# A change to a kernel

A Trainium2 kernel in raw Bass. Each change is traced through the code before it is run; then its result is given, and at the end why.

## The inputs

From the reference program:

~~~python
kernel_name = 'mk_macaron_d2_jaxref_r4_6ea76e'
~~~

The reference program's inputs, by name, type and shape:

~~~text
L0_attn_x: float32 [8, 1024, 256]
L0_attn_w_qkv: float32 [256, 768]
L0_attn_w_out: float32 [256, 256]
L0_attn_b_out: float32 [256]
L0_ffn_Wr: float32 [256, 8]
L0_ffn_br: float32 [8]
L0_ffn_W_up: float32 [4, 256, 682]
L0_ffn_b_up: float32 [4, 682]
L0_ffn_W_down: float32 [8, 682, 256]
L0_ffn_b_down: float32 [8, 256]
L1_attn_ln_gamma: float32 [256]
L1_attn_ln_beta: float32 [256]
L1_attn_in_proj_w: float32 [1024, 256]
L1_attn_conv_w: float32 [512, 1, 4]
L1_attn_conv_b: float32 [512]
L1_attn_x_proj_w: float32 [96, 512]
L1_attn_dt_proj_w: float32 [512, 64]
L1_attn_dt_proj_b: float32 [512]
L1_attn_A_log: float32 [512, 16]
L1_attn_D: float32 [512]
L1_attn_out_proj_w: float32 [256, 512]
L1_ffn_W_r: float32 [256, 256]
L1_ffn_W_k: float32 [256, 256]
L1_ffn_W_v: float32 [256, 256]
L1_ffn_mu_r: float32 [256]
L1_ffn_mu_k: float32 [256]
~~~

## The kernel

This version passes the check below. Parts that the changes do not touch are left out, as marked.

~~~python
import concourse.bass as bass
from concourse import mybir
from contextlib import ExitStack
fp32 = mybir.dt.float32
bf16 = mybir.dt.bfloat16
fp16 = mybir.dt.float16
i32 = mybir.dt.int32
ACT = mybir.ActivationFunctionType
ALU = mybir.AluOpType
AX = mybir.AxisListType
P = 128
B, L, D = 8, 1024, 256
N_TOK = B * L
LT = L // P
DH = D // P
TILES = N_TOK // P
BANK = 512
# ... lines 18 to 30 left out
        self.eng, self.sem, self.base, self.n = eng, sem, 0, 0
# ... lines 32 to 42 left out
class Pool_:
# ... lines 44 to 50 left out
    def sb(self, name, shape, dt=fp32):
        return self.ctx.enter_context(self.nc.sbuf_tensor(f"{self.stage}_{name}", shape, dt))
    def ps(self, name, shape, dt=fp32):
        return self.ctx.enter_context(self.nc.psum_tensor(f"{self.stage}_{name}", shape, dt))
    def sem(self, name):
        self.all_sems.append(self.nc.alloc_semaphore(f"{self.stage}_{name}"))
        return self.all_sems[-1]
    def sems(self, name, n=2):
        return [self.sem(f"{name}{u}") for u in range(n)]
# ... lines 60 to 66 left out
        ins = dve.bn_aggr(mv[:, t, :], stats[:, t, :])
# ... lines 68 to 73 left out
        ins = dve.tensor_scalar(xn[:, t, :], x[:, t, :], mv[:, t, 0:1], rstd[:, t:t + 1],
                                ALU.subtract, ALU.mult)
# ... lines 76 to 84 left out
def moe(nc, tag, x_in, x_out, xn_dram, Wr, br, Wup, bup, Wdown, bdown, consts, front=None):
# ... lines 86 to 98 left out
def moe_router(nc, tag, x_in, x_out, xn_dram, Wr, br, consts, logit, fixed, front):
    with ExitStack() as ctx:
        a = Pool_(nc, ctx, tag)
        QC = 32
        NX, NO, NN, NPS = 5, 4, 3, 8
        ident = a.sb("ident", [P, P])
# ... lines 105 to 139 left out
        with nc.Block() as block:
# ... lines 141 to 286 left out
            def _(dve):
                def summed(b):
                    dve.wait_ge(xb_ready, b + 1)
                    for k in range(4):
                        dve.wait_ge(o_ready, 4 * b + k + 1)
                        y = xt[b % NX][:, 2 * k:2 * k + 2, :].rearrange("p t d -> p (t d)")
                        dve.tensor_tensor(y, y, bank(b, "o", k)[:, :], ALU.add).then_inc(y_ready, 1)
# ... lines 294 to 530 left out
def moe_ffn(nc, tag, x_out, xn_dram, wup, bu, bu_hi, Wdown, bdown, ident, slots):
# ... lines 532 to 534 left out
    with ExitStack() as ctx:
# ... lines 536 to 560 left out
        with nc.Block() as block:
# ... lines 562 to 572 left out
            def _(pool):
# ... lines 574 to 583 left out
                def add(n):
# ... lines 585 to 628 left out
            def _(dve):
# ... lines 630 to 635 left out
                def scale(n):
# ... lines 637 to 708 left out
NH, HD = 16, 16
# ... lines 710 to 730 left out
def qkv(nc, tag, x_in, qs, ks, vs, Wqkv, consts, group0):
    with ExitStack() as ctx:
        a = Pool_(nc, ctx, tag)
        ident = a.sb("ident", [P, P])
# ... lines 735 to 940 left out
def attention(nc, tag, qs, ks, vs, oT, rdd, consts, group0, next_in, next_tiles):
    with ExitStack() as ctx:
# ... lines 943 to 977 left out
        NU = len(UNITS)
        DIAGS = [n for n, (kt, q0, _) in enumerate(UNITS) if q0 == kt * P]
        FIRSTS, LASTS = (0, 4), (3, NU - 1)
# ... lines 981 to 985 left out
        LAG = 2
# ... lines 987 to 1008 left out
        upto, done, k, work = [], 0, 0, 0
# ... lines 1010 to 1024 left out
        with nc.Block() as block:
# ... lines 1026 to 1130 left out
            def _(act):
# ... lines 1132 to 1136 left out
                for k in range(GROUPS * NU):
# ... lines 1138 to 1141 left out
                    for i, (x, c) in enumerate(SHARES[n]):
                        s = slots_to(k) + i
                        act.wait_ge(e_ready, s + 1)
                        act.activation(wt[k % NW][:, x:x + c, 0:q1 - q0],
                                       psE[s % NE][:, 0:c * (q1 - q0)].rearrange("p (x q) -> p x q", x=c), ACT.Exp,
                                       scale=HD ** -0.5).then_inc(w_ready, 1)
# ... lines 1148 to 1202 left out
            def _(pe):
# ... lines 1204 to 1260 left out
                for k in range(GROUPS * NU):
# ... lines 1262 to 1264 left out
                    early = (k - LAG) % NU not in FIRSTS
# ... lines 1266 to 1276 left out
def channel_mix(nc, tag, x_in, x_out, WrT, WkT, WvT, mu, consts):
    with ExitStack() as ctx:
        a = Pool_(nc, ctx, tag)
        ident = a.sb("ident", [P, P])
# ... lines 1281 to 1284 left out
        NX, NPS = 5, 8
# ... lines 1286 to 1292 left out
        before = a.sb("before", [P, 2, DH, L])
# ... lines 1294 to 1316 left out
        with nc.Block() as block:
# ... lines 1318 to 1354 left out
            def _(act):
# ... lines 1356 to 1367 left out
                def shifted(b, k):
# ... lines 1369 to 1373 left out
                    act.activation(before[:, m, h, :], xT[b % 2][:, h, 0:L], ACT.Copy,
                                   scale=omu[:, m, h:h + 1]).then_inc(before_ready, 1)
# ... lines 1376 to 1411 left out
            def _(dve):
# ... lines 1413 to 1425 left out
                def normed(b, t):
# ... lines 1427 to 1431 left out
                    dve.tensor_scalar(xn[b % 2][:, t, :], xt[b % NX][:, t, :], mv[b % 2][:, t, 0:1],
                                      rstd[b % 2][:, t:t + 1], ALU.subtract, ALU.mult).then_inc(xn_ready, 1)
                def mixed(b):
                    if b >= 2:
                        dve.wait_ge(r_ready, 4 * (b - 1))
                    for k in range(4):
                        m, h = 1 - k // 2, k % 2
                        dve.wait_ge(before_ready, 4 * b + k + 1)
                        dve.scalar_tensor_tensor(mix[b % 2][:, m, h, :], xT[b % 2][:, h, 1:1 + L], mus[:, m, h:h + 1],
                                                 before[:, m, h, :], ALU.mult, ALU.add).then_inc(mix_ready, 1)
# ... lines 1442 to 1444 left out
                dve.tensor_scalar(omu[:, :, :], mus[:, :, :], -1.0, 1.0, ALU.mult, ALU.add).then_inc(omu_ready, 1)
# ... lines 1446 to 1456 left out
                for b in range(B):
# ... lines 1458 to 1462 left out
                    for c in range(4):
# ... lines 1464 to 1467 left out
                        dve.scalar_tensor_tensor(y[:, c, :], bank(b, "v", c)[:, :], 0.5, sg[:, c, :],
                                                 ALU.mult, ALU.mult).then_inc(y_ready, 1)
# ... lines 1470 to 1473 left out
            def _(pe):
# ... lines 1475 to 1497 left out
                for i, (b, kind, k) in enumerate(USES):
# ... lines 1499 to 1503 left out
                    elif kind == "k":
# ... lines 1505 to 1507 left out
                    elif kind == "r":
# ... lines 1509 to 1515 left out
DI, NS, TAPS, DTR = 512, 16, 4, 64
IT_ = DI // P
XR = DTR + 2 * NS
EPS2 = 1e-6
DG = 32
NB = P // DG
NQ = NS // NB
# ... lines 1523 to 1525 left out
def due(n, c):
    if n < TWICE:
        return T_B + 2 + (n * LT + c) * 40 // (TWICE * LT)
    if n < 2 * NB:
        return 56 + c // 4
# ... lines 1531 to 1537 stand in the diff
        slot = early["diag"][:, :, :, :].rearrange("p n c q -> p n (c q)")
        def over(n, parts):
            return slot[:, n:n + parts, :]
        w_in = dlt0[:, 0:2, :].rearrange("p r t -> p (r t)").rearrange("p (h e) -> p h e", h=DH)
# ... lines 1542 to 1550 left out
        NX, NCV, NPS, NDU = 3, 3, 4, 3
# ... lines 1552 to 1556 left out
        mv = [a.sb(f"mv{u}", [P, LT, 2]) for u in range(2)]
        veps, veps2 = a.sb("veps", [P, LT]), a.sb("veps2", [P, LT])
        r1 = a.sb("r1", [P, LT])
# ... lines 1560 to 1571 stand in the diff
        bn_ready, stats_ready, p_step, scales_ready = (a.sem(n) for n in ("bn_ready", "stats_ready", "p_step", "scales_ready"))
        r12_ready, r1_ready = a.sem("r12_ready"), a.sem("r1_ready")
        xm_ready, xr_ready = a.sem("xm_ready"), a.sem("xr_ready")
        t_ready, hT_ready = a.sem("t_ready"), a.sem("hT_ready")
        u_ready, z_ready, xp_ready, dt_ready = (a.sem(n) for n in ("u_ready", "z_ready", "xp_ready", "dt_ready"))
        c0_ready, c_step, cv_ready, uc_ready = (a.sem(n) for n in ("c0_ready", "c_step", "cv_ready", "uc_ready"))
        zs_ready, xd_ready = a.sem("zs_ready"), a.sem("xd_ready")
        ab_ready, ex_ready, ln_ready, pos_ready = (a.sem(n) for n in ("ab_ready", "ex_ready", "ln_ready", "pos_ready"))
# ... lines 1580 to 1590 stand in the diff
            USES += [(b_, k, j) for k, j in (("u", 0), ("u", 1), ("z", 0), ("u", 2), ("z", 1), ("u", 3), ("z", 2), ("z", 3))]
            USES += [(b_ + 1, "t", 0)] if b_ + 1 < B else [(b_, "tb", 0)]
            USES += [(b_, "xp", 0)]
            USES += [(b_ + 1, "t", 1)] if b_ + 1 < B else []
            USES += [(b_, "dt", j) for j in range(IT_)]
        USES += [(B - 1, "tu", 0)]
# ... lines 1597 to 1617 stand in the diff
                def load(b):
                    sp.dma_start(xt[b % NX][:, :, :], rows(x_in, b)).then_inc(x_loaded[b % NX], 16)
                def residual(b):
                    sp.wait_ge(xr_ready, b + 1)
# ... lines 1622 to 1630 stand in the diff
                    sp.dma_start(dst, src).then_inc(consts_loaded, 16)
                load(1)
# ... lines 1633 to 1635 left out
                sp.dma_start(gsum[:, :], consts["gsum"]).then_inc(scan_loaded, 16)
# ... lines 1637 to 1639 left out
                for b in range(B):
                    if b == B - 1:
                        sp.wait_ge(z_ready, IT_ * b)
                        sp.wait_ge(xd_stored, 32 * b)
                        sp.wait_ge(du_stored[0], 16 * len(range(0, IT_ * (b - 1), NDU)))
                        sp.dma_start(b_rows[0:NS, :], bcd[0][0:NS, :]).then_inc(rows_loaded, 16)
                        sp.dma_start(du_rows[:, :], dud[0][0:P, :]).then_inc(du0_loaded, 16)
# ... lines 1647 to 1650 left out
                    for j in range(IT_):
                        if b and j:
                            deltas(b - 1, j - 1)
                        sp.wait_ge(zs_ready, IT_ * b + j + 1)
                        sp.dma_start(zsd[b][j * P:(j + 1) * P, :], zs[j][:, :]).then_inc(zs_stored[j], 16)
                    if 1 <= b < B - 1:
# ... lines 1657 to 1673 stand in the diff
                                sp.dma_start(ct[DG * k:DG * (k + 1), g, :],
                                             bcd[0][n:n + 1, :].to_broadcast([DG, L])).then_inc(ct_loaded, 16)
                for j in range(IT_):
                    deltas(B - 1, j)
                sp.wait_ge(scan_loaded, 32)
                sp.wait_ge(dlt_loaded, 16 * NB)
                sp.wait_ge(ct_loaded, 16 * NB * NQ)
                sp.wait_ge(xr_stored, 16 * B)
                sp.wait_ge(xd_stored, 32 * B)
                for j in range(IT_):
# ... lines 1684 to 1696 stand in the diff
                    if b >= 2:
                        pool.wait_ge(xm_ready, b - 1)
# ... lines 1699 to 1702 left out
                    pool.tensor_scalar(veps2[:, :], v, 1.0 + EPS2, EPS * EPS2, ALU.mult, ALU.add).then_inc(p_step, 1)
                    pool.wait_ge(p_step, 2 * b + 1)
                    pool.tensor_tensor(r12[b % 2][:, :], veps2[:, :], neg_half[:, :], ALU.pow).then_inc(r12_ready, 1)
                    pool.tensor_scalar(veps[:, :], v, EPS, None, ALU.add).then_inc(p_step, 1)
# ... lines 1707 to 1709 left out
                    pool.tensor_scalar(one_r[b % 2][:, :], r1[:, :], 1.0, None, ALU.add).then_inc(scales_ready, 1)
                    pool.tensor_tensor(mr[b % 2][:, :], m, r1[:, :], ALU.mult).then_inc(scales_ready, 1)
                scales(0)
                scales(1)
                for b in range(B):
                    if b:
                        for j in range(IT_):
# ... lines 1717 to 1722 stand in the diff
                    if b >= 2 and h == 0:
                        act.wait_ge(z_ready, IT_ * (b - 1))
                    act.wait_ge(t_ready, DH * b + h + 1)
                    act.activation(hT[b % 2][:, h, :], ps[place(b, "t", h)][:, :], ACT.Identity,
                                   scale=gamma(h), bias=beta(h)).then_inc(hT_ready, 1)
                def tap_last(b, j):
# ... lines 1729 to 1732 left out
                    act.activation(cv[n % NCV][:, :], ps[place(b, "u", j)][:, :], ACT.Identity,
                                   scale=tap(j, TAPS - 1), bias=conv_b(j)).then_inc(c0_ready, 1)
                def silu_u(b, j):
                    n = IT_ * b + j
                    act.wait_ge(cv_ready, n + 1)
                    if b >= 2:
                        act.wait_ge(uc_stored[b % 2], 16 * (b // 2))
                        act.wait_ge(du_ready, IT_ * (b - 2) + j + 1)
                    act.activation(uc[b % 2][:, j, :], cv[n % NCV][:, :], ACT.Silu).then_inc(uc_ready, 1)
                def silu_z(b, j):
                    act.wait_ge(z_ready, IT_ * b + j + 1)
                    if b:
                        act.wait_ge(zs_stored[j], 16 * b)
                    act.activation(zs[j][:, :], ps[place(b, "z", j)][:, :], ACT.Silu).then_inc(zs_ready, 1)
                def x_dbl(b):
                    act.wait_ge(xp_ready, b + 1)
                    if b:
                        act.wait_ge(xd_stored, 32 * b)
# ... lines 1751 to 1753 left out
                def absolute(b, j):
                    act.wait_ge(dt_ready, IT_ * b + j + 1)
                    if b >= 2:
                        act.wait_ge(du_ready, IT_ * (b - 2) + j + 1)
                        act.wait_ge(dl_stored[b % 2], 16 * IT_ * (b // 2))
                    act.activation(dl[b % 2][j][:, :], ps[place(b, "dt", j)][:, :], ACT.Abs, bias=dt_b(j)).then_inc(ab_ready, 1)
                def exponential(b, j):
                    act.wait_ge(ab_ready, IT_ * b + j + 1)
                    act.activation(dl[b % 2][j][:, :], dl[b % 2][j][:, :], ACT.Exp, scale=-1.0).then_inc(ex_ready, 1)
                def logarithm(b, j):
                    act.wait_ge(ex_ready, IT_ * b + j + 1)
                    act.activation(dl[b % 2][j][:, :], dl[b % 2][j][:, :], ACT.Ln, bias=1.0).then_inc(ln_ready, 1)
# ... lines 1766 to 1770 left out
                for b in range(B):
# ... lines 1772 to 1783 left out
                    else:
                        act.wait_ge(b_turned, 1)
                        act.copy(bt0[:, :, :].rearrange("p c n -> p (c n)"),
                                 ps[place(b, "tb", 0)][:, 0:LT * NS]).then_inc(bt_ready, 1)
# ... lines 1788 to 1805 left out
                act.activation(aneg[:, :], aneg[:, :], ACT.Exp).then_inc(aneg_step, 1)
                act.wait_ge(aneg_step, 1)
# ... lines 1808 to 1813 stand in the diff
            def _(dve):
                def stat(b, t):
# ... lines 1816 to 1828 left out
                def normed(b):
# ... lines 1830 to 1833 left out
                    for t in range(LT):
                        ins = dve.tensor_scalar(xm[b % 2][:, t, :], xt[b % NX][:, t, :], mv[b % 2][:, t, 0:1],
                                                r12[b % 2][:, t:t + 1], ALU.subtract, ALU.mult)
# ... lines 1837 to 1845 left out
                def convolved(b, j):
                    n = IT_ * b + j
                    dve.wait_ge(c0_ready, n + 1)
                    for i, k in enumerate(range(TAPS - 2, -1, -1)):
# ... lines 1850 to 1854 left out
                        ins = dve.scalar_tensor_tensor(cv[n % NCV][:, back:], ps[place(b, "u", j)][:, 0:L - back], tap(j, k),
                                                       cv[n % NCV][:, back:], ALU.mult, ALU.add)
                        ins.then_inc(c_step if k else cv_ready, 1)
                def positive(b, j):
                    dve.wait_ge(ab_ready, IT_ * b + j + 1)
                    if b:
                        dve.wait_ge(dl_ready, IT_ * (b - 1) + j + 1)
                    dve.tensor_scalar(pos[j][:, :], ps[place(b, "dt", j)][:, :], dt_b(j), 0.0, ALU.add,
                                      ALU.max).then_inc(pos_ready, 1)
                def diagonals(part):
                    if part[0] == FIRST[0]:
                        dve.wait_ge(bt_ready, 1)
                        dve.wait_ge(xr_stored, 16 * B)
                        dve.wait_ge(t_ready, DH * B)
                    for n, m in part:
                        dve.tensor_tensor(slot[:, n, 0:m * P].rearrange("p (c q) -> p c q", q=P),
                                          ident[:, :].rearrange("p (o d) -> p o d", o=1).to_broadcast([P, m, P]),
                                          bt0[:, 0:m, n:n + 1].to_broadcast([P, m, P]), ALU.mult).then_inc(diag_made, 1)
# ... lines 1873 to 1880 left out
                for j in range(IT_):
                    convolved(0, j)
                    if j == IT_ - 1:
# ... lines 1884 to 1894 stand in the diff
                        for j in range(IT_):
                            convolved(b + 1, j)
                    if b + 3 < B:
# ... lines 1898 to 1907 stand in the diff
                    b, kind, j = use
                    if kind == "u":
                        pe.wait_ge(cv_ready, IT_ * b + j + 1)
                    elif kind == "z":
                        pe.wait_ge(zs_ready, IT_ * b + j + 1)
                    elif kind == "t":
                        pe.wait_ge(hT_ready, DH * b + j + 1)
                    elif kind == "xp":
                        pe.wait_ge(xd_ready, 2 * b + 2)
                    elif kind == "tb":
# ... lines 1918 to 1920 left out
                def turn(dst, b, h):
                    pe.wait_ge(xm_ready, b + 1)
                    for t in range(LT):
                        ins = pe.transpose(dst[:, t * P:(t + 1) * P], xm[b % 2][:, t, h * P:(h + 1) * P], ident[:, :])
# ... lines 1925 to 1946 left out
                for i, (b, kind, j) in enumerate(USES):
# ... lines 1948 to 1952 left out
                    elif kind == "u":
                        project(dst, b, j, u_ready)
                    elif kind == "z":
                        project(dst, b, IT_ + j, z_ready)
                    elif kind == "xp":
                        x_dbl(dst, b)
                    elif kind == "tb":
                        pe.wait_ge(rows_loaded, 16)
                        for c in range(LT):
                            ins = pe.transpose(dst[:, c * NS:(c + 1) * NS], b_rows[0:NS, c * P:(c + 1) * P], ident[0:NS, 0:NS])
                        ins.then_inc(b_turned, 1)
                    elif kind == "tu":
                        pe.wait_ge(du0_loaded, 16)
                        for c in range(LT):
                            ins = pe.transpose(dst[:, c * P:(c + 1) * P], du_rows[:, c * P:(c + 1) * P], ident[:, :])
# ... lines 1968 to 1990 stand in the diff
        dlt_loaded, du_loaded = a.sems("dlt_loaded"), a.sem("du_loaded")
        turned, turn_copied = a.sem("turned"), a.sem("turn_copied")
        diag_ready, zeroed = a.sem("diag_ready"), a.sem("zeroed")
        dA_ready, dB_ready, scanned, weighed = a.sem("dA_ready"), a.sem("dB_ready"), a.sem("scanned"), a.sem("weighed")
        weighed_dve = a.sem("weighed_dve")
        summed, ys_ready, ys_stored, passed = a.sem("summed"), a.sem("ys_ready"), a.sem("ys_stored"), a.sem("passed")
        SCANNED0, WEIGHED0, SUMMED0, YS0 = 4, 10, 2, 1
        BEFORE = 1
        BY_POOL = UPB - len(BY_DVE)
        def pool_count(b, k):
            return WEIGHED0 + BY_POOL * b + k + 1 - sum(d <= k for d in BY_DVE)
        def dve_count(b, k):
            return len(BY_DVE) * b + sum(d <= k for d in BY_DVE)
        def place(n, u):
            return n + NS if u and n < TWICE else n
        BLOCKS = [[(n, c) for n in range(NS) for c in range(NC) if due(n, c) == k] for k in range(2 * UPB)]
# ... lines 2007 to 2024 left out
        with nc.Block() as block:
            @block.sync
            def _(sp):
                sp.sem_inc(du_loaded, 16)
                sp.sem_inc(dlt_loaded[0], 16 * NB)
                for g in range(NQ):
                    sp.sem_inc(ct_loaded[g], 16 * NB)
                def deltas(b, j, k):
                    sp.dma_start(dlt[j % 2][DG * k:DG * (k + 1), :, :],
                                 dd[b][j * P:(j + 1) * P, :].rearrange("(r d) t -> d r t", d=DG)).then_inc(dlt_loaded[j % 2], 16)
                def weights(b, g):
                    for k in range(NB):
                        n = NS + NB * g + k
                        sp.dma_start(ct[DG * k:DG * (k + 1), g, :],
                                     bcd[b][n:n + 1, :].to_broadcast([DG, L])).then_inc(ct_loaded[g], 16)
                def inputs(b, j, count):
                    hold(sp, turned, count, passed)
                    sp.dma_start(du[:, :], dud[b][j * P:(j + 1) * P, :]).then_inc(du_loaded, 16)
                def step(b, u, last):
                    for j in range(IT_):
# ... lines 2045 to 2047 left out
                        if rows_first:
                            hold(sp, turned, TURNS * b + 2, passed)
                            sp.dma_start(du[0:NS, :], bcd[b + 1][0:NS, :]).then_inc(du_loaded, 16)
                        elif more:
                            inputs(b + (j + 1) // IT_, (j + 1) % IT_, TURNS * b + turn_count(j + 1, last))
                        if more:
                            for k in range(NB):
                                if rows_first and k == NB - 1:
                                    inputs(b, 1, TURNS * b + turn_count(1, last))
                                hold(sp, scanned, SCANNED0 + UPB * b + s + 3 * k, passed)
                                deltas(b + (j + 1) // IT_, (j + 1) % IT_, k)
                    if not last:
# ... lines 2060 to 2065 stand in the diff
                act.sem_inc(ys_ready, YS0)
                act.sem_inc(ys_stored, 16)
                act.sem_inc(turn_copied, 2)
                act.sem_inc(diag_ready, sum(c == NC - 1 for n, c in MADE_FIRST))
                def block_(n, c, u):
                    ins = act.activation(diag[:, place(n, u), c, :], ident[:, :], ACT.Copy, scale=bt[u][:, c, n:n + 1])
                    if c == NC - 1:
                        ins.then_inc(diag_ready, 1)
                def out(b, j):
                    s = IT_ * b + j
                    act.wait_ge(summed, SUMMED0 + BEFORE + NQ * (s + 1))
                    act.wait_ge(ys_stored, 16 * (s + 2))
                    act.copy(ys[:, :], psY[:, :]).then_inc(ys_ready, 1)
                    hold(act, ys_ready, YS0 + s + 2, passed)
                    act.dma_start(yd[b + 1][j * P:(j + 1) * P, :], ys[:, :]).then_inc(ys_stored, 16)
                def step(b, u, last):
                    slot = {t: (i + 2) % 3 for i, (kind, t) in enumerate(order(last)) if kind == "turn"}
                    for j in range(IT_):
                        act.wait_ge(dlt_loaded[j % 2], 64 * (2 * b + j // 2 + 1))
                        for q in range(SU):
# ... lines 2086 to 2090 left out
                            else:
                                act.wait_ge(weighed, pool_count(b, was) - BY_POOL * back)
                            act.activation(hs[k % RING][:, :], dlt[j % 2][:, q % NB, :], ACT.Exp,
                                           scale=aneg[:, k:k + 1]).then_inc(dA_ready, 1)
                            t = TURN_AT.get(k - 1)
                            if t in slot:
                                act.wait_ge(turned, TURNS * b + turn_count(t, last) + 1)
                                if t == 0:
                                    act.copy(bt[1 - u][:, :, :].rearrange("p c n -> p (c n)"),
                                             psB[slot[t]][:, 0:NC * NS]).then_inc(turn_copied, 1)
                                    act.wait_ge(turn_copied, TURNS * b + turn_count(t, last) + 1)
                                else:
                                    act.copy(duT[t % 2][:, :, :].rearrange("p c d -> p (c d)"),
                                             psB[slot[t]][:, :]).then_inc(turn_copied, 1)
# ... lines 2105 to 2119 left out
            def _(pe):
                pe.sem_inc(turned, 2)
                pe.sem_inc(summed, SUMMED0)
# ... lines 2123 to 2139 left out
                def sums(b, G):
                    g = G % NQ
                    pe.wait_ge(weighed, pool_count(b, NB * G + NB - 1))
# ... lines 2143 to 2146 left out
                    for c in range(0, L, BANK):
                        for r in range(NB):
                            ins = pe.matmul(psY[DG * r:DG * (r + 1), c:c + BANK], gsum[:, :],
                                            hc[NB * (g % 2) + r][:, c:c + BANK], start=(g == 0), stop=(g == NQ - 1))
                    ins.then_inc(summed, 1)
                def step(b, u, last):
                    uses = order(last)
                    before = order(False)
                    for i, (kind, x) in enumerate(uses):
# ... lines 2156 to 2162 left out
                        if kind == "turn":
                            loads = TURNS * b + turn_count(x, last)
                            if x:
                                hold(pe, du_loaded, 16 * loads, passed)
                                turn_u(s, du)
# ... lines 2168 to 2173 left out
                        if j == 0 and q % NB == 0:
                            pe.wait_ge(diag_ready, NS * b + NB * (q // NB + 1))
                        unit(x, s, u, j)
# ... lines 2177 to 2194 stand in the diff
                    dve.wait_ge(ct_loaded[g], 64 * (b + 1))
                    dve.wait_ge(scanned, SCANNED0 + UPB * b + k + 1)
                    dve.tensor_tensor(hc[NB * (g % 2) + r][:, :], hs[k % RING][:, :], ct[:, g, :], ALU.mult).then_inc(weighed_dve, 1)
                def step(b, u, last):
                    for k in range(UPB):
# ... lines 2200 to 2202 left out
                        dve.tensor_tensor_scan(hs[k % RING][:, :], hs[k % RING][:, :], psB[s][:, :], 0.0, ALU.mult,
                                               ALU.add).then_inc(scanned, 1)
                        if k - 1 in BY_DVE:
                            product(b, k - 1)
# ... lines 2207 to 2217 stand in the diff
                        if k < SU and r == 0:
                            pool.wait_ge(ct_loaded[g], 64 * (b + 1))
                        if r == 0:
                            pool.wait_ge(summed, SUMMED0 + BEFORE + UPB // NB * b + k // NB - 1)
# ... lines 2222 to 2224 left out
                        pool.tensor_tensor(hc[NB * (g % 2) + r][:, :], hs[k % RING][:, :], ct[:, g, :], ALU.mult).then_inc(weighed, 1)
                sequences(pool, step)
def mamba_mix(nc, tag, x_res, yd, ucd, zsd, w_outT, d_vec, x_out, WrT, WkT, WvT, mu, consts):
    with ExitStack() as ctx:
        a = Pool_(nc, ctx, tag)
        ident = a.sb("ident", [P, P])
# ... lines 2231 to 2236 left out
        NX, NPS = 4, 8
        g = [a.sb(f"g{u}", [P, IT_, L]) for u in range(2)]
        uc = [a.sb(f"uc{j}", [P, L]) for j in range(IT_)]
        zs = [a.sb(f"zs{j}", [P, L]) for j in range(IT_)]
# ... lines 2241 to 2247 left out
        before = a.sb("before", [P, 2, DH, L])
# ... lines 2249 to 2257 left out
        g_loaded = [a.sems(f"g_loaded{u}", IT_) for u in range(2)]
        uc_loaded, zs_loaded = a.sems("uc_loaded", IT_), a.sems("zs_loaded", IT_)
        x_loaded, xo_stored = a.sems("x_loaded", NX), a.sems("xo_stored")
# ... lines 2261 to 2278 left out
        with nc.Block() as block:
            @block.sync
            def _(sp):
                def load(b):
# ... lines 2283 to 2287 left out
                    if b:
                        for j in range(IT_):
                            sp.dma_start(g[b % 2][:, j, :], yd[b][j * P:(j + 1) * P, :]).then_inc(g_loaded[b % 2][j], 16)
                    for j in range(IT_):
# ... lines 2292 to 2294 left out
                        else:
                            sp.dma_start(g[0][:, j, :], yd[0][j * P:(j + 1) * P, :]).then_inc(g_loaded[0][j], 16)
                        sp.dma_start(uc[j][:, :], ucd[b][j * P:(j + 1) * P, :]).then_inc(uc_loaded[j], 16)
                        sp.dma_start(zs[j][:, :], zsd[b][j * P:(j + 1) * P, :]).then_inc(zs_loaded[j], 16)
                    sp.dma_start(xt[u][:, :, :], rows(x_res, b)).then_inc(x_loaded[u], 16)
# ... lines 2300 to 2309 left out
            def _(pool):
# ... lines 2311 to 2314 left out
                def gates(b):
                    for j in range(IT_):
                        pool.wait_ge(zs_loaded[j], 16 * (b + 1))
                        pool.wait_ge(skip_ready, IT_ * b + j + 1)
                        pool.tensor_tensor(g[b % 2][:, j, :], g[b % 2][:, j, :], zs[j][:, :], ALU.mult).then_inc(gated, 1)
# ... lines 2320 to 2342 left out
            def _(act):
# ... lines 2344 to 2357 left out
                def shifted(b):
                    act.wait_ge(xT_ready, 4 * (b + 1))
                    for k in range(4):
                        m, h = 1 - k // 2, k % 2
                        act.activation(before[:, m, h, :], xT[:, h, 0:L], ACT.Copy,
                                       scale=omu[:, m, h:h + 1]).then_inc(before_ready, 1)
# ... lines 2364 to 2389 left out
            def _(dve):
# ... lines 2391 to 2397 left out
                def summed(b, k):
                    if k == 0:
                        dve.wait_ge(x_loaded[b % NX], 16 * (b // NX + 1))
                        if b:
                            dve.wait_ge(stats_ready, b)
                    dve.wait_ge(o_ready, 4 * b + k + 1)
                    x = xt[b % NX][:, 2 * k:2 * k + 2, :].rearrange("p t d -> p (t d)")
                    dve.tensor_tensor(x, x, bank(b, "o", k)[:, :], ALU.add).then_inc(sum_ready, 1)
                    dve.wait_ge(sum_ready, 4 * b + k + 1)
                    for t in (2 * k, 2 * k + 1):
                        dve.bn_stats(stats[:, t, :], xt[b % NX][:, t, :]).then_inc(bn_ready, 1)
# ... lines 2409 to 2576 left out
def build(nc, x, out, w, c):
    def dram(name, shape, dt=fp32):
        return nc.dram_tensor(name, shape, dt).ap()
    x1, x3, x4, res = (dram(n, [N_TOK, D]) for n in ("x1", "x3", "x4", "res"))
# ... lines 2581 to 2585 left out
    bcd = dram("bcd", [B, 2 * NS, L])
    dd, dud, ucd, zsd = (dram(n, [B, DI, L]) for n in ("dd", "dud", "ucd", "zsd"))
    yd = dram("yd", [1 + B, DI, L])
# ... lines 2589 to 2604 left out
    channel_mix(nc, "c1", x3, x4, *mixing, c)
    with ExitStack() as ctx:
# ... lines 2607 to 2615 stand in the diff
    import concourse.bacc as bacc
    from concourse.bass_utils import run_bass_kernel_spmd
# ... lines 2618 to 2628 left out
~~~

## The check

Each version is built for the chip and then run in the instruction-level simulator with its race detector on. The run must end, and the outputs must be finite and agree with the reference within bounds. A version can fail by a data race, a semaphore race, a deadlock, NaN or inf, wrong values, a read of memory that it has not written, or a refusal by the build. The simulator fills memory that was never written with NaN and refuses most reads of bytes that still belong to an earlier tile. The race detector takes semaphore waits and drains, with what follows from them, as order. Queue order serves between TensorE's matmuls and transposes, except in the row-tile case below; on another engine it does not order a compute instruction's write after an earlier compute instruction's read, whatever the distance. It also counts as data races, when nothing orders them, two engines on one PSUM bank and 32-partition quadrant, reads included; two matmuls from different row tiles of one tiling mode into one bank and quadrant; and two Pool instructions in which different Q7 cores both read or both write the same 16 partitions, the cores being counted from each operand's start partition. A wait on an engine's compute instruction covers its earlier compute instructions. Most reads of SBUF or PSUM bytes last written under another tensor's name are refused, padding included.

## Change 1, to the kernel above

~~~diff
--- before.py
+++ after.py
@@ -1531,7 +1531,7 @@
     return 59 + ((n - 2 * NB) * LT + c) * 14 // (2 * NB * LT)
 MADE_FIRST = [(n, c) for n in range(NS) for c in range(LT) if due(n, c) < UPB]
 FIRST = [(n, sum(m == n for m, c in MADE_FIRST)) for n in range(NS) if (n, 0) in MADE_FIRST]
-def mamba_inputs(nc, tag, x_in, x_res, dd, dud, bcd, ucd, zsd, w, consts, early):
+def mamba_inputs(nc, tag, x_in, x_res, dd, dud, bcd, ucd, zsd, w, consts, early, tail):
     with ExitStack() as ctx:
         a = Pool_(nc, ctx, tag)
         ident, gsum, aneg, ct, dlt0, duT0, bt0 = (early[n] for n in ("ident", "gsum", "aneg", "ct", "dlt0", "duT0", "bt0"))
@@ -1560,12 +1560,12 @@
         r12, one_r, mr = ([a.sb(f"{n}{u}", [P, LT]) for u in range(2)] for n in ("r12", "one_r", "mr"))
         hT = [over(12 + 2 * u, 2) for u in range(2)]
         cv = [dlt0[:, 2, :], dlt0[:, 3, :], duT0[:, :, :].rearrange("p c d -> p (c d)")]
-        zs = [slot[:, 20 + j, :] for j in range(3)] + [a.sb("zs3", [P, L])]
+        zs = [slot[:, 20 + j, :] for j in range(3)] + [early["hc7"][:, :]]
         uc = [over(16, IT_), a.sb("uc1", [P, IT_, L])]
         xd = a.sb("xd", [P, L])
-        dl = [[ct[:, j, :] for j in range(IT_)], [a.sb(f"dl1_{j}", [P, L]) for j in range(IT_)]]
+        dl = [[ct[:, j, :] for j in range(IT_)], [early["dlt1"][:, j, :] for j in range(IT_)]]
         pos = [a.sb(f"pos{j}", [P, L]) for j in range(IT_)]
-        du = [a.sb(f"du{u}", [P, L]) for u in range(NDU)]
+        du = [early[f"work{u}"][:, :] for u in range(NDU)]
         ps = [a.ps(f"ps{k}", [P, L]) for k in range(NPS)]
         consts_loaded, fills_ready = a.sem("consts_loaded"), a.sem("fills_ready")
         x_loaded, xr_stored = a.sems("x_loaded", NX), a.sem("xr_stored")
@@ -1580,11 +1580,11 @@
         dl_ready, du_ready = a.sem("dl_ready"), a.sem("du_ready")
         dl_last, du_last = a.sem("dl_last"), a.sem("du_last")
         zs_stored, uc_stored, xd_stored = a.sems("zs_stored", IT_), a.sems("uc_stored"), a.sem("xd_stored")
-        dl_stored, du_stored = a.sems("dl_stored"), a.sems("du_stored", NDU)
+        dl_stored, du_stored = tail[0:2], tail[2:5]
         scan_loaded, rows_loaded, du0_loaded = a.sem("scan_loaded"), a.sem("rows_loaded"), a.sem("du0_loaded")
         dlt_loaded, ct_loaded, aneg_step = a.sem("dlt_loaded"), a.sem("ct_loaded"), a.sem("aneg_step")
         b_turned, du_turned, bt_ready, duT_ready = (a.sem(n) for n in ("b_turned", "du_turned", "bt_ready", "duT_ready"))
-        diag_made = a.sem("diag_made")
+        diag_made, late_made, zero_made = a.sem("diag_made"), a.sem("late_made"), a.sem("zero_made")
         b_rows, du_rows = slot[:, 12, :], slot[:, 13, :]
         USES = [(0, "t", 0), (0, "t", 1)]
         for b_ in range(B):
@@ -1597,21 +1597,29 @@
         order_of = {use: i for i, use in enumerate(USES)}
         def place(b, kind, j):
             return order_of[(b, kind, j)] % NPS
-        def summed(b):
-            return dl_ready if b < B - 1 else dl_last
-        def multiplied(b):
-            return du_ready if b < B - 1 else du_last
+        LAST_BY_POOL = 1
+        BY_DVE_FIRST = FIRST[0:9]
+        def by_dve(b, j):
+            return b == B - 1 and j != LAST_BY_POOL
+        def summed(b, j):
+            return dl_last if by_dve(b, j) else dl_ready
+        def multiplied(b, j):
+            return du_last if by_dve(b, j) else du_ready
         def made(b, j):
-            return IT_ * b + j + 1 if b < B - 1 else j + 1
+            return j + 1 - (j > LAST_BY_POOL) if by_dve(b, j) else IT_ * b + (j if b < B - 1 else 0) + 1
+        def products(n):
+            return du[n % NDU] if n < IT_ * B - 1 else zs[3]
         def deltas(eng, b, j):
             n = IT_ * b + j
             eng.wait_ge(ln_ready, n + 1)
             eng.wait_ge(pos_ready, n + 1)
-            eng.tensor_tensor(dl[b % 2][j][:, :], pos[j][:, :], dl[b % 2][j][:, :], ALU.add).then_inc(summed(b), 1)
-            eng.wait_ge(summed(b), made(b, j))
-            if n >= NDU:
+            eng.tensor_tensor(dl[b % 2][j][:, :], pos[j][:, :], dl[b % 2][j][:, :], ALU.add).then_inc(summed(b, j), 1)
+            eng.wait_ge(summed(b, j), made(b, j))
+            if n == IT_ * B - 1:
+                eng.wait_ge(zs_stored[3], 16 * B)
+            elif n >= NDU:
                 eng.wait_ge(du_stored[n % NDU], 16 * (n // NDU))
-            eng.tensor_tensor(du[n % NDU][:, :], dl[b % 2][j][:, :], uc[b % 2][:, j, :], ALU.mult).then_inc(multiplied(b), 1)
+            eng.tensor_tensor(products(n)[:, :], dl[b % 2][j][:, :], uc[b % 2][:, j, :], ALU.mult).then_inc(multiplied(b, j), 1)
         with nc.Block() as block:
             @block.sync
             def _(sp):
@@ -1622,9 +1630,9 @@
                     sp.dma_start(rows(x_res, b), xr[:, :, :]).then_inc(xr_stored, 16)
                 def deltas(b, j):
                     n = IT_ * b + j
-                    sp.wait_ge(multiplied(b), made(b, j))
+                    sp.wait_ge(multiplied(b, j), made(b, j))
                     sp.dma_start(dd[b][j * P:(j + 1) * P, :], dl[b % 2][j][:, :]).then_inc(dl_stored[b % 2], 16)
-                    sp.dma_start(dud[b][j * P:(j + 1) * P, :], du[n % NDU][:, :]).then_inc(du_stored[n % NDU], 16)
+                    sp.dma_start(dud[b][j * P:(j + 1) * P, :], products(n)[:, :]).then_inc(du_stored[n % NDU], 16)
                 load(0)
                 for dst, src in ((ident[:, :], consts["ident"]), (vec[:, :], w["vec"]),
                                  (w_in[:, :, :], w["w_in"].rearrange("(h p) e -> p h e", p=P))):
@@ -1657,17 +1665,18 @@
                         residual(b + 1)
                     sp.wait_ge(uc_ready, IT_ * (b + 1))
                     sp.dma_start(ucd.rearrange("b (j p) t -> b p j t", p=P)[b], uc[b % 2][:, :, :]).then_inc(uc_stored[b % 2], 16)
+                    if b == B - 1:
+                        sp.wait_ge(z_ready, IT_ * B)
+                        for k in range(NB):
+                            sp.dma_start(dlt0[DG * k:DG * (k + 1), :, :],
+                                         dd[0][0:P, :].rearrange("(r d) t -> d r t", d=DG)).then_inc(dlt_loaded, 16)
                     if b:
                         deltas(b - 1, IT_ - 1)
                     sp.wait_ge(xd_ready, 2 * b + 2)
                     for c, lo in ((0, DTR), (BANK, 0)):
                         sp.dma_start(bcd[b][:, c:c + BANK], xd[lo:lo + 2 * NS, c:c + BANK]).then_inc(xd_stored, 16)
                     if b == B - 1:
-                        sp.wait_ge(z_ready, IT_ * B)
                         sp.wait_ge(dl_stored[0], 16 * IT_ * (B // 2))
-                        for k in range(NB):
-                            sp.dma_start(dlt0[DG * k:DG * (k + 1), :, :],
-                                         dd[0][0:P, :].rearrange("(r d) t -> d r t", d=DG)).then_inc(dlt_loaded, 16)
                         for g in range(NQ):
                             for k in range(NB):
                                 n = NS + NB * g + k
@@ -1684,13 +1693,12 @@
                     sp.wait_ge(zs_stored[j], 16 * B)
                 for u in range(2):
                     sp.wait_ge(uc_stored[u], 16 * (B // 2))
-                    sp.wait_ge(dl_stored[u], 16 * IT_ * (B // 2))
-                for u in range(NDU):
-                    sp.wait_ge(du_stored[u], 16 * len(range(u, IT_ * B, NDU)))
             @block.gpsimd
             def _(pool):
                 pool.memset(neg_half[:, :], -0.5).then_inc(fills_ready, 1)
+                pool.memset(early["zero"][:, :], 0.0).then_inc(zero_made, 1)
                 pool.wait_ge(fills_ready, 1)
+                pool.wait_ge(zero_made, 1)
                 def scales(b):
                     m, v = mv[b % 2][:, :, 0], mv[b % 2][:, :, 1]
                     pool.wait_ge(stats_ready, b + 1)
@@ -1717,6 +1725,7 @@
                             deltas(pool, b - 1, j)
                     if b + 2 < B:
                         scales(b + 2)
+                deltas(pool, B - 1, LAST_BY_POOL)
             @block.scalar
             def _(act):
                 def turned(b, h):
@@ -1808,6 +1817,11 @@
                 act.mul(aneg[:, :], aneg[:, :], -1.0).then_inc(aneg_step, 1)
                 act.wait_ge(du_turned, 1)
                 act.copy(duT0[:, :, :].rearrange("p c d -> p (c d)"), ps[place(B - 1, "tu", 0)][:, :]).then_inc(duT_ready, 1)
+                for n, m in FIRST[len(BY_DVE_FIRST):]:
+                    for c in range(m):
+                        ins = act.activation(slot[:, n, c * P:(c + 1) * P], ident[:, :], ACT.Copy, scale=bt0[:, c, n:n + 1])
+                    ins.then_inc(late_made, 1)
+                act.wait_ge(late_made, len(FIRST) - len(BY_DVE_FIRST))
                 act.wait_ge(aneg_step, 2)
                 act.wait_ge(duT_ready, 1)
             @block.vector
@@ -1884,11 +1898,11 @@
                         gathered(2)
                 for b in range(B):
                     if b == B - 1:
-                        diagonals(FIRST[0:5])
+                        diagonals(BY_DVE_FIRST[0:5])
                     for j in range(IT_):
                         positive(b, j)
                     if b == B - 1:
-                        diagonals(FIRST[5:9])
+                        diagonals(BY_DVE_FIRST[5:])
                     if b + 2 < B:
                         normed(b + 2)
                     if b + 1 < B:
@@ -1898,10 +1912,9 @@
                         gathered(b + 3)
                     if b + 2 < B:
                         residual(b + 2)
-                for j in range(IT_):
+                for j in (0, 2, 3):
                     deltas(dve, B - 1, j)
-                diagonals(FIRST[9:])
-                dve.wait_ge(diag_made, len(FIRST))
+                dve.wait_ge(diag_made, len(BY_DVE_FIRST))
             @block.tensor
             def _(pe):
                 def released(use):
@@ -1968,23 +1981,21 @@
                         ins.then_inc(du_turned, 1)
                     else:
                         delta(dst, b, j)
-def mamba_scan(nc, tag, dd, dud, bcd, yd, early):
+def mamba_scan(nc, tag, dd, dud, bcd, yd, early, tail):
     NC = L // P
     LAG_ = 4
     SU = NQ * NB
     RING = 4
-    ZERO = 5
     BY_DVE = ()
     with ExitStack() as ctx:
         a = Pool_(nc, ctx, tag)
         ident, gsum, aneg, diag, ct = (early[n] for n in ("ident", "gsum", "aneg", "diag", "ct"))
         bt = [early["bt0"], a.sb("bt1", [P, NC, NS])]
-        dlt = [early["dlt0"], a.sb("dlt1", [P, NB, L])]
-        duT = [early["duT0"], a.sb("duT1", [P, NC, P])]
-        du = a.sb("du", [P, L])
+        dlt = [early["dlt0"], early["dlt1"]]
+        duT = [early["duT0"][:, :, :], early["work0"][:, :].rearrange("p (c d) -> p c d", d=P)]
+        du, ys = early["work1"], early["work2"]
         hs = [a.sb(f"hs{k}", [P, L]) for k in range(RING)]
-        hc = [a.sb(f"hc{k}", [P, L]) for k in range(2 * NB)]
-        ys = a.sb("ys", [P, L])
+        hc = [a.sb(f"hc{k}", [P, L]) for k in range(2 * NB - 1)] + [early["hc7"]]
         psB = [a.ps(f"psB{k}", [P, L]) for k in range(3)]
         psY = a.ps("psY", [P, L])
         ct_loaded = a.sems("ct_loaded", NQ)
@@ -2060,6 +2071,11 @@
                         for g in range(NQ):
                             hold(sp, weighed, pool_count(b, SU * (IT_ - 1) + NB * (g + 1) - 1), passed)
                             weights(b + 1, g)
+                dl_stored, du_stored = tail[0:2], tail[2:5]
+                for v in range(2):
+                    sp.wait_ge(dl_stored[v], 16 * IT_ * (B // 2))
+                for v in range(3):
+                    sp.wait_ge(du_stored[v], 16 * len(range(v, IT_ * B, 3)))
                 sequences(sp, step)
             @block.scalar
             def _(act):
@@ -2177,18 +2193,14 @@
                         G = (x - LAG_ - NB + 1) // NB
                         if (x - LAG_ - NB + 1) % NB == 0:
                             sums(b if G >= 0 else b - 1, G % (UPB // NB))
-                pe.wait_ge(weighed, WEIGHED0)
-                pe.wait_ge(zeroed, 2 * NB - ZERO)
                 for c in range(0, L, BANK):
-                    for r in range(NB):
-                        pe.matmul(psY[DG * r:DG * (r + 1), c:c + BANK], gsum[:, :], hc[r][:, c:c + BANK], start=True, stop=False)
+                    pe.matmul(psY[:, c:c + BANK], early["zero"][:, :], ct[:, 0, c:c + BANK], start=True, stop=False)
+                pe.wait_ge(zeroed, NB)
                 sequences(pe, step)
                 sums(B - 1, UPB // NB - 1)
             @block.vector
             def _(dve):
                 dve.sem_inc(scanned, SCANNED0)
-                for k in range(ZERO, 2 * NB):
-                    dve.memset(hc[k][:, :], 0.0).then_inc(zeroed, 1)
                 def product(b, k):
                     g, r = k % SU // NB, k % NB
                     dve.wait_ge(summed, SUMMED0 + BEFORE + UPB // NB * b + k // NB - 1)
@@ -2207,11 +2219,12 @@
                 sequences(dve, step)
             @block.gpsimd
             def _(pool):
-                for k in range(ZERO):
-                    pool.memset(hc[k][:, :], 0.0).then_inc(weighed, 1)
-                pool.wait_ge(weighed, ZERO)
-                pool.sem_inc(weighed, WEIGHED0 - ZERO)
-                pool.wait_ge(zeroed, 2 * NB - ZERO)
+                pool.sem_inc(weighed, WEIGHED0)
+                for k in range(NB, 2 * NB):
+                    if k == 2 * NB - 1:
+                        pool.wait_ge(tail[3], 16 * len(range(1, IT_ * B, 3)))
+                    pool.memset(hc[k][:, :], 0.0).then_inc(zeroed, 1)
+                pool.wait_ge(zeroed, NB)
                 def step(b, u, last):
                     for k in range(UPB):
                         g, r = k % SU // NB, k % NB
@@ -2607,9 +2620,11 @@
         a = Pool_(nc, ctx, "n")
         early = {n: a.sb(n, shape) for n, shape in (
             ("ident", [P, P]), ("gsum", [P, DG]), ("aneg", [P, UPB]), ("diag", [P, NS + TWICE, LT, P]), ("ct", [P, NQ, L]),
-            ("dlt0", [P, NB, L]), ("duT0", [P, LT, P]), ("bt0", [P, LT, NS]))}
-        mamba_inputs(nc, "s1", x4, res, dd, dud, bcd, ucd, zsd, w, c, early)
-        mamba_scan(nc, "s2", dd, dud, bcd, yd, early)
+            ("dlt0", [P, NB, L]), ("zero", [P, P]), ("duT0", [P, LT, P]), ("bt0", [P, LT, NS]),
+            ("dlt1", [P, NB, L]), ("work0", [P, L]), ("work1", [P, L]), ("work2", [P, L]), ("hc7", [P, L]))}
+        tail = a.sems("dl_stored") + a.sems("du_stored", 3)
+        mamba_inputs(nc, "s1", x4, res, dd, dud, bcd, ucd, zsd, w, c, early, tail)
+        mamba_scan(nc, "s2", dd, dud, bcd, yd, early, tail)
     mamba_mix(nc, "s3", res, yd[1:], ucd, zsd, w["w_mout"], w["d_vec"], out, *mixing, c)
 def kernel(**inputs):
     import numpy as np
~~~

### Trace

1. The diff, hunk by hunk.
- `mamba_inputs` takes `tail`.
- `zs[3]` becomes `early["hc7"]`, `dl[1]` becomes `early["dlt1"]`, and `du` becomes work0..2.
- `dl_stored` and `du_stored` come from `tail`; `late_made` and `zero_made` are new.
- The last batch's deltas are split: j=1 on Pool, j=0,2,3 on DVE. Product 31 goes to `zs[3]`.
- The `dlt0` load moves ahead of the `dl_stored[0]` wait.
- The final `dl_stored`/`du_stored` waits move into the scan's sync stream.
- Pool fills `zero`. Act makes the diagonals of `FIRST[9:]`.
- The scan takes dlt1, work0 (duT[1]), work1 (du), work2 (ys) and hc7 from `early`.
- psY is opened by a zero matmul; Pool zeroes hc4..7.
- `build` allocates the new tensors and `tail`.

2. Counts of the split. For b=7, `made` gives j=0→1, j=2→2, j=3→3 on `dl_last`/`du_last`, which matches DVE's order 0,2,3. For j=1 it gives 28+0+1=29 on `dl_ready`/`du_ready`, and Pool has made 28 before. Each semaphore keeps one incrementing engine. `positive(7,j)` asks for at most 28. The counts agree.

3. Product slots. n=28 uses du[1] and waits for 16*9; the earlier users 1,4..25 are nine. n=29 uses du[2] and waits for 144 (2..26, nine). n=30 uses du[0] and waits for 160 (0..27, ten). n=31 uses zs[3] after `zs_stored[3]` 128, whose last store is issued in sync's b=7 loop. Its store increments du_stored[1], giving 11 stores, 176. `len(range(1,32,3))` is 11. Only the full total is awaited after n=28, so a mixture of the two stores cannot satisfy a wait early.

4. Moved `dlt0` load: is dd[0][0:P] written by then? The store is in `deltas(0,0)`. Act's `absolute(2,j)` waits for `dl_stored[0]` 16*4=64, when only batch 0's four stores exist. The chain ab_ready, then Pool's deltas, then sync's `multiplied(2,..)` carries that to sync long before b=7. For the overwrite, w_in lies in rows 0,1 and is released by `z_ready` 32; cv lies in rows 2,3 and is released by `uc_ready` 32. Could z_ready block sync? All four zs_ready of batch 7 were already awaited, and they need z_ready 32. It cannot.

5. Act's late diagonals. `due` for n=8,9 is all below 64; for n=10, c=0..6. TWICE must be below 8 by the branch order, and slot 22 needs it to be at least 7, so FIRST is n=0..10, provided that the unseen T_B keeps n<7 early. Act writes slots 9 and 10. What frees them? DVE's first `diagonals` waits for xr_stored 128 and t_ready 16 before `positive(7,0)`. Use "tu" takes the PSUM slot of ("dt",0), four uses before. Its release line is left out; any correct release needs pos_ready 29. Act waits `du_turned`, hence it follows DVE's waits.

6. Act reads bt0 as a scale after writing it itself, and the Trainium skill (VectorE page) warns that a ScalarE accumulator output used as the next op's `scale` can be stale. ("tb") is followed by xp, dt0, dt1, dt2, so dt2 reuses its slot after bt_ready, and act then waits for dt_ready of dt2. That orders the read. `late_made` 2 is met by two last-c increments.

7. psY opening. `zero` is [P,P] with 128 columns, so each matmul writes [128,512], one bank, start=True. The operand ct[:,0,:] was loaded and awaited at 16*NB*NQ, so it is finite and the product is 0. The first sum is `sums(-1,15)`: pool_count(-1,63)=10-64+64=10, met by `sem_inc(weighed, 10)`; it reads hc4..7, all zeroed and awaited by `zeroed` 4. The PSUM page says start=True clears and then sets bits in the quadrants written, so accumulation with g=3 adds to zero. hc0..3 are now first read after Pool's products write them. Pool's group 1 writes hc4 after summed 3, that is, after that first sum.

8. hc7: its memset waits tail[3]=du_stored[1] for 176, which covers product 31's store. The zs store is awaited at the end of the inputs. The tensor name is the same throughout.

9. dlt1 and work1 are written only by sync DMAs, after sync's added waits: 256 for both dl_stored and 176, 176, 160 for du_stored. work0 is written by act's turn copy, which waits `turned`; PE waits du_loaded from a DMA issued after those waits. These are ordered.

10. work2 as ys: who orders the first act copy after product 29's store? `BEFORE = 1` and `yd[1 + B]` suggest a first `out(-1,3)`, waiting for summed 3 and ys_stored 16. Summed 3 comes through `zeroed`, behind which Pool has waited only for du_stored[1]. Cover by a turn needs one met before that point. PE's sum falls at x=3, and act must call `out` before k=12, because weighed(8) needs summed 4. The bt turn is first in batch 0: sync loads rows first, after its tail waits, and `inputs(b,1)` holds on that turn before the fourth delta DMA. If T_B+1 is no later than `out`'s k, act is ordered. T_B, TURN_AT and the call of `out` are left out, so this stays open.

11. Space. Early holds 512+128+256+94208+16384+16384+512+4096+512+16384+12288+4096=165760 bytes. The scan adds bt1 512, hs 16384 and hc 28672, giving 211328 against about 208 KiB. The inputs stage grows by 512 bytes; its printed large tensors reach 202624, with small ones unseen. Two semaphores are added.

12. Weighing. All printed counts, names and initial values hold. The riskiest access is act's first write of work2 against the store on du_stored[2]; an early bt turn, reached through `pe` waiting for du_loaded after sync's `sp.wait_ge(du_stored[v], ...)`, would close it. The early rows load makes that plausible but unproved. The forecast is a narrow pass, with a data race on work2 as the alternative.

Verdict before the run: it passes the check (chance of passing: 58 in 100).

### Result

The version passed the check. It also gave the right result on a Trainium2 chip.

## Why change 1 passed

A near version read memory that it had not written, or went out of bounds:

~~~text
RuntimeError: Attempt to read data for sbuf tensor s1_du0 (id: 309) accessed memory that's potentially conflicting with
  - s2_hc5 (line 52, 
~~~

From that version to this one (the hunks that bear on the fault; 3 others are left out):

~~~diff
--- before.py
+++ after.py
@@ -1561,10 +1561,10 @@
         hT = [over(12 + 2 * u, 2) for u in range(2)]
         cv = [dlt0[:, 2, :], dlt0[:, 3, :], duT0[:, :, :].rearrange("p c d -> p (c d)")]
-        zs = [slot[:, 20 + j, :] for j in range(3)] + [a.sb("zs3", [P, L])]
+        zs = [slot[:, 20 + j, :] for j in range(3)] + [early["hc7"][:, :]]
         uc = [over(16, IT_), a.sb("uc1", [P, IT_, L])]
         xd = a.sb("xd", [P, L])
-        dl = [[ct[:, j, :] for j in range(IT_)], [a.sb(f"dl1_{j}", [P, L]) for j in range(IT_)]]
+        dl = [[ct[:, j, :] for j in range(IT_)], [early["dlt1"][:, j, :] for j in range(IT_)]]
         pos = [a.sb(f"pos{j}", [P, L]) for j in range(IT_)]
-        du = [a.sb(f"du{u}", [P, L]) for u in range(NDU)]
+        du = [early[f"work{u}"][:, :] for u in range(NDU)]
         ps = [a.ps(f"ps{k}", [P, L]) for k in range(NPS)]
         consts_loaded, fills_ready = a.sem("consts_loaded"), a.sem("fills_ready")
@@ -1991,10 +1992,9 @@
         ident, gsum, aneg, diag, ct = (early[n] for n in ("ident", "gsum", "aneg", "diag", "ct"))
         bt = [early["bt0"], a.sb("bt1", [P, NC, NS])]
-        dlt = [early["dlt0"], a.sb("dlt1", [P, NB, L])]
-        duT = [early["duT0"], a.sb("duT1", [P, NC, P])]
-        du = a.sb("du", [P, L])
+        dlt = [early["dlt0"], early["dlt1"]]
+        duT = [early["duT0"][:, :, :], early["work0"][:, :].rearrange("p (c d) -> p c d", d=P)]
+        du, ys = early["work1"], early["work2"]
         hs = [a.sb(f"hs{k}", [P, L]) for k in range(RING)]
-        hc = [a.sb(f"hc{k}", [P, L]) for k in range(2 * NB)]
-        ys = a.sb("ys", [P, L])
+        hc = [a.sb(f"hc{k}", [P, L]) for k in range(2 * NB - 1)] + [early["hc7"]]
         psB = [a.ps(f"psB{k}", [P, L]) for k in range(3)]
         psY = a.ps("psY", [P, L])
@@ -2223,4 +2222,6 @@
                 pool.sem_inc(weighed, WEIGHED0)
                 for k in range(NB, 2 * NB):
+                    if k == 2 * NB - 1:
+                        pool.wait_ge(tail[3], 16 * len(range(1, IT_ * B, 3)))
                     pool.memset(hc[k][:, :], 0.0).then_inc(zeroed, 1)
                 pool.wait_ge(zeroed, NB)
@@ -2620,6 +2621,7 @@
         early = {n: a.sb(n, shape) for n, shape in (
             ("ident", [P, P]), ("gsum", [P, DG]), ("aneg", [P, UPB]), ("diag", [P, NS + TWICE, LT, P]), ("ct", [P, NQ, L]),
-            ("dlt0", [P, NB, L]), ("zero", [P, P]), ("duT0", [P, LT, P]), ("bt0", [P, LT, NS]))}
-        tail = a.sems("dl_stored") + a.sems("du_stored", 3) + [a.sem("xd_stored")]
+            ("dlt0", [P, NB, L]), ("zero", [P, P]), ("duT0", [P, LT, P]), ("bt0", [P, LT, NS]),
+            ("dlt1", [P, NB, L]), ("work0", [P, L]), ("work1", [P, L]), ("work2", [P, L]), ("hc7", [P, L]))}
+        tail = a.sems("dl_stored") + a.sems("du_stored", 3)
         mamba_inputs(nc, "s1", x4, res, dd, dud, bcd, ucd, zsd, w, c, early, tail)
         mamba_scan(nc, "s2", dd, dud, bcd, yd, early, tail)
~~~

The change moves `sp.wait_ge(dl_stored[u], ...)` and `sp.wait_ge(du_stored[u], ...)` out of the inputs stage, so its last stores may still read SBUF when the scan starts. The place most easily broken is any source of those stores. The near version kept `a.sb(f"du{u}", [P, L])` there, and the scan's own tensors were laid over the freed bytes. Its message names `s1_du0` as read while `s2_hc5` holds the bytes. The pair is likely the last store from `du[0]` (product 30) against Pool's `memset(hc[5])`, which waited for no store.

Here `du = [early[f"work{u}"][:, :] ...]`, `early["dlt1"]` and `early["hc7"]` keep the bytes and the name through both stages, so an unwaited `hc4..hc6` memset cannot land on them. The one early buffer that Pool zeroes in the scan, `hc7`, is guarded by `pool.wait_ge(tail[3], 16 * len(range(1, IT_ * B, 3)))`, 176, which includes product 31's store. The reuses of `dlt1`, `work0` and `work1` follow sync's waits of 256, 256, 176, 176 and 160. `xd` stays a stage tensor, and `sp.wait_ge(xd_stored, 32 * B)` stays before the stage ends.

The deciding rule, that most reads of bytes last written under another tensor's name are refused, comes from the check and the message.

The trace in hindsight. Steps 8 and 9 decided it: same name throughout, and a store wait before each reuse of `hc7`, `dlt1`, `work0` and `work1`. 

Recounted: 11, 11 and 10 stores; 29 on `du_ready`; `pool_count` 10; 165760, 211328 and 202624 bytes all hold. Step 5 guesses at the unseen `TWICE` and T_B; 7 is the value that fits, since 8 would add 4096 bytes and pass about 208 KiB. Steps 5 and 6 lean on left-out PSUM release lines.

Step 10 left `work2` open because the call of `out` is unprinted. The simulator pass settles that its race detector finds the write ordered; the chip run shows only a right result.

To carry over. When a stage's final store waits are moved into the next stage, check that every source buffer of those stores keeps its allocation and name across both stages, and that each first overwrite there follows a wait that covers the buffer's last store.
